# A change to a kernel

A Trainium2 kernel in raw Bass. Each change is traced through the code before it is run; then its result is given, and at the end why.

## The inputs

From the reference program:

~~~python
kernel_name = 'mk_xattn_ffn_d1_seqx_r8_439aa6'
~~~

The reference program's inputs, by name, type and shape:

~~~text
x: float32 [8, 256, 128]
ctx_1024: float32 [8, 512, 128]
L0_xattn_Wq: float32 [128, 128]
L0_xattn_Wk: float32 [128, 128]
L0_xattn_Wv: float32 [128, 128]
L0_xattn_Wo: float32 [128, 128]
L0_ffn_Wg: float32 [8, 128]
L0_ffn_ln_scale: float32 [8, 128]
L0_ffn_ln_bias: float32 [8, 128]
L0_ffn_W1: float32 [8, 128, 32]
L0_ffn_b1: float32 [8, 32]
L0_ffn_W2: float32 [8, 32, 128]
L0_ffn_b2: float32 [8, 128]
~~~

## The kernel

This version passes the check below. Parts that the changes do not touch are left out, as marked.

~~~python
import concourse.bass as bass
from concourse import mybir
from contextlib import ExitStack
F32 = mybir.dt.float32
BF16 = mybir.dt.bfloat16
ALU = mybir.AluOpType
ACT = mybir.ActivationFunctionType
AX = mybir.AxisListType
P = 128
HEADS = 16
LN_EPS = 1e-5
PARTS = 3
GH = 4
DVE_BANKS = 4
def cross_attention_moe(nc, x, ctx, Wq, Wk, Wv, Wo, Wg, ln_scale, ln_bias, W1, b1, W2, b2, out):
    B, N, D = x.shape
    L = ctx.shape[1]
    C = D // HEADS
    NB, LB = N // P, L // P
    GROUPS = HEADS // GH
    BANKS = GH * LB // 2
    KROWS = PARTS * PARTS * C
    TERM = PARTS * C
    E, H = b1.shape
    EH = E * H
    HB = EH // P
    T = B * NB
    SCALE = float(D) ** -0.5
    RING = DVE_BANKS
    LASTG = B * GROUPS
    HALF = HEADS // 2
    LOADS = PARTS + 1
    k_parts_dram = nc.dram_tensor("k_parts_dram", [PARTS, P, L], BF16, kind="Internal").ap()
    q_parts_dram = nc.dram_tensor("q_parts_dram", [PARTS, PARTS, P, N], BF16, kind="Internal").ap()
    with ExitStack() as stack:
        def sb(name, shape, dt=F32):
            return stack.enter_context(nc.sbuf_tensor(name, shape, dt))
        def bank(name):
            return stack.enter_context(nc.psum_tensor(name, [P, 512], F32))
        def sem(name):
            return stack.enter_context(nc.semaphore(name))
        ident = sb("ident", [P, P])
        ident_bf = sb("ident_bf", [P, P], BF16)
# ... lines 44 to 46 left out
        x2_all = sb("x2_all", [P, B, NB, D])
# ... lines 48 to 54 left out
        zero = sb("zero", [P, 1])
# ... lines 56 to 76 left out
        wg_t = sb("wg_t", [P, E])
# ... lines 78 to 80 left out
        w1_s = sb("w1_s", [P, E, H])
# ... lines 82 to 89 left out
        own_bias = sb("own_bias", [P, HB, E])
        bias_sum = sb("bias_sum", [P, HB])
        hid_bias = sb("hid_bias", [P, HB])
        xh = sb("xh", [P, 4, D])
        xh_t = sb("xh_t", [P, 2, 512])
        logits = sb("logits", [P, 4, E])
        top = sb("top", [P, 4])
        first = sb("first", [P, 4, E])
        ftop = sb("ftop", [P, 4])
        order = sb("order", [P, E])
        onehot = sb("onehot", [P, 2, 4, PARTS, E], BF16)
        hid = sb("hid", [P, 2, HB, 512])
        hid_m = sb("hid_m", [P, 2, HB, 512])
        mask_bf = sb("mask_bf", [PARTS * E, 2, 512], BF16)
        expand = sb("expand", [E, HB, P], BF16)
        stats2 = sb("stats2", [P, NB, 6])
        mean_var2 = sb("mean_var2", [P, NB, 2])
        f_tmp = sb("f_tmp", [P, 6, NB])
        ffn_scale = sb("ffn_scale", [P, B, NB])
        ffn_mean = sb("ffn_mean", [P, B, NB])
        y_sb = sb("y_sb", [P, 2, 4, D])
        S = [bank(f"scores{i}") for i in range(RING)]
        O = bank("o_acc")
        TB = bank("transposes")
        PB = bank("projections")
        M = bank("mixed")
# ... lines 116 to 125 left out
                "k_split q_split k_parts_ready q_parts_ready k_stored q_stored half0_loaded half1_loaded "
                "scores_ready max_ready exps_done recip_ready v_hat_ready pv_done o_copied o_transposed "
                "den_ready o_normed o_t_transposed o_t_copied wo_projected x2_ready").split()]
        (f_small, xh_ready, xh_transposed, xh_t_ready, hid_projected, gelu_done,
         logits_projected, logits_copied, top_done, first_done, ftop_done, onehot_ready, masks_projected, mask_t_ready,
         hid_masked, y_projected, y_ready, y_stored0, y_stored1, w1_scaled, bias_projected, bias_masked, bias_summed,
         hid_bias_ready, b2_stage, b2_split_ready, b2_parts_loaded) = [
            sem(n) for n in (
                "f_small xh_ready xh_transposed xh_t_ready hid_projected gelu_done "
                "logits_projected logits_copied top_done first_done ftop_done onehot_ready masks_projected mask_t_ready "
                "hid_masked y_projected y_ready y_stored0 y_stored1 w1_scaled bias_projected bias_masked bias_summed "
                "hid_bias_ready b2_stage b2_split_ready b2_parts_loaded").split()]
        half_loaded = (half0_loaded, half1_loaded)
        y_stored = (y_stored0, y_stored1)
        def need(eng, semaphore, value):
            if not isinstance(value, int) or value > 0:
                eng.wait_ge(semaphore, value)
        AHEAD = 3
        PV_AT = ((1, 6), (2, 0), (2, 1), (2, 3))
        LOOPS = B - 2
        SMALL = 8
        def schedule(eng, step, before=None):
            for G in range(AHEAD):
                if G == 2 and before is not None:
                    before()
                step(G, 0, G)
            with eng.Fori(0, LOOPS) as r:
                for i in range(AHEAD, AHEAD + GROUPS):
                    step(r * GROUPS + i, r + i // GROUPS, i % GROUPS)
            for G in range(LOOPS * GROUPS + AHEAD, LASTG):
                step(G, G // GROUPS, G % GROUPS)
        def finish_with(front, back, eng, step):
            step(LASTG, B, 0)
            front(0)
            step(LASTG + 1, B, 1)
            front(1)
            step(LASTG + 2, B, 2)
            back(0)
            for c in range(2, T // 4):
                front(c)
                back(c - 1)
            back(T // 4 - 1)
        def stages_next(G):
            return not isinstance(G, int) or G // GROUPS + 1 < B
        def norms_ahead(G):
            return not isinstance(G, int) or G // GROUPS + 2 < B
        def finishes(G):
            return not isinstance(G, int) or G >= GROUPS
        def live(G):
            return not isinstance(G, int) or 0 <= G < LASTG
        def split(eng, full, rest, parts, stage_done, ready, b):
            zeros = zero[0:full.shape[0], :].to_broadcast([full.shape[0], full.shape[1]])
            eng.tensor_tensor(parts[:, 0, :], full[:, :], zeros, ALU.add).then_inc(stage_done, 1)
            eng.wait_ge(stage_done, 3 * b + 1)
            eng.tensor_tensor(rest[:, :], full[:, :], parts[:, 0, :], ALU.subtract).then_inc(stage_done, 1)
            eng.wait_ge(stage_done, 3 * b + 2)
            eng.tensor_tensor(parts[:, 1, :], rest[:, :], zeros, ALU.add).then_inc(stage_done, 1)
            eng.wait_ge(stage_done, 3 * b + 3)
            eng.tensor_tensor(parts[:, 2, :], rest[:, :], parts[:, 1, :], ALU.subtract).then_inc(ready, 1)
        block = stack.enter_context(nc.Block())
        @block.sync
        def _(sp):
            def load_ctx(b):
                sp.dma_start(ctx_in[:, :, :], ctx[b].rearrange("(k p) d -> p k d", p=P)).then_inc(ctx_loaded, 16)
            def heads_of(half):
                return slice(half * HALF, (half + 1) * HALF)
            def load_k(half):
                kd = k_parts_dram.rearrange("b (c h) l -> (b c) h l", h=HEADS)[:, heads_of(half), :]
                for a in range(PARTS):
                    sp.dma_start(k_stack[a * TERM:(a + 1) * TERM, heads_of(half), :], kd).then_inc(half_loaded[half], 16)
            def load_q(half):
                qd = q_parts_dram.rearrange("a b (c h) n -> (a b c) h n", h=HEADS)[:, heads_of(half), :]
                sp.dma_start(q_stack[0:KROWS, heads_of(half), :], qd).then_inc(half_loaded[half], 16)
            def store_k(b):
                sp.wait_ge(k_parts_ready, b + 1)
                sp.dma_start(k_parts_dram.rearrange("b p l -> p b l"), k_parts[:, :, :]).then_inc(k_stored, 16)
                sp.wait_ge(k_stored, (b + 1) * 16)
            def store_q(b):
                sp.wait_ge(q_parts_ready, b + 1)
                for t in range(PARTS):
                    sp.dma_start(q_parts_dram[:, t].rearrange("a p n -> p a n"), q_parts[:, :, :]).then_inc(q_stored, 16)
                sp.wait_ge(q_stored, (b + 1) * 16 * PARTS)
# ... lines 208 to 221 left out
            with nc.allow_non_contiguous_dma(reason="small weights"):
# ... lines 223 to 225 left out
                sp.dma_start(w1_raw[:, :, :], W1.rearrange("e d h -> d e h")).then_inc(small_loaded, 16)
                sp.dma_start(b1_col[:, :], b1.rearrange("(a e) h -> (e h) a", a=HB)).then_inc(small_loaded, 16)
            sp.dma_start(w2_sb[:, :, :], W2.rearrange("(a e) h d -> (e h) a d", a=HB)).then_inc(small_loaded, 16)
            sp.dma_start(b2_sb[:, :], b2).then_inc(small_loaded, 16)
            def batch(b, more):
# ... lines 231 to 234 left out
                store_k(b + 1)
                sp.wait_ge(scores_ready, (b * GROUPS + 2) * BANKS)
                load_k(0)
                store_q(b + 1)
                load_q(0)
                sp.wait_ge(scores_ready, (b * GROUPS + 4) * BANKS)
                load_k(1)
                load_q(1)
# ... lines 243 to 245 left out
            sp.wait_ge(b2_split_ready, 1)
            for a in range(PARTS):
                sp.dma_start(b2_parts[a * E:(a + 1) * E, :], b2_split[:, a, :]).then_inc(b2_parts_loaded, 16)
            for c in range(T // 4):
                sp.wait_ge(y_ready, c + 1)
                sp.dma_start(out[2 * c:2 * c + 2].rearrange("b (s p) d -> p (b s) d", p=P),
                             y_sb[:, c % 2, :, :]).then_inc(y_stored[c % 2], 16)
# ... lines 253 to 255 left out
        def _(pool):
# ... lines 257 to 263 left out
            pool.memset(eps[:, :], LN_EPS).then_inc(consts_ready, 1)
            pool.memset(zero[:, :], 0.0).then_inc(consts_ready, 1)
            pool.wait_ge(consts_ready, 3)
            def make_rstd(b):
                pool.wait_ge(moments_ready, 2 * (b + 1))
                need(pool, xn_ready, b)
                pool.tensor_tensor(rstd[:, :], mean_var[:, :, 1], eps[:, :], ALU.add).then_inc(eps_added, 1)
                pool.wait_ge(eps_added, b + 1)
                pool.tensor_tensor(rstd[:, :], rstd[:, :], minus_half[:, 0:NB], ALU.pow).then_inc(rstd_ready, 1)
            def split_k(b):
                pool.wait_ge(k_copied, b + 1)
                need(pool, k_stored, 16 * b)
                split(pool, kf, k_rest, k_parts, k_split, k_parts_ready, b)
            def split_q(b):
                pool.wait_ge(q_copied, b + 1)
                need(pool, q_stored, 16 * PARTS * b)
                split(pool, qf, q_rest, q_parts, q_split, q_parts_ready, b)
            def make_v_hat(G, b, g):
                pool.wait_ge(recip_ready, G + 1)
                pool.wait_ge(v_copied, b + 1)
                slot = g
                pool.tensor_tensor(
                    v_hat[:, slot, :, :, 0:C + 1],
                    v_ones[:, :, GH * g:GH * g + GH, :].rearrange("p l h c -> p h l c"),
                    recip_sum[:, slot, :].rearrange("p (h l) -> p h l", h=GH).unsqueeze(3)
                    .to_broadcast([P, GH, LB, C + 1]),
                    ALU.mult).then_inc(v_hat_ready, 1)
            def x_norm(b):
                pool.tensor_tensor(xm[:, :, :], x_all[:, b, :, :],
                                   mean_var[:, :, 0:1].to_broadcast([P, NB, D]), ALU.subtract).then_inc(mean_taken, 1)
                pool.wait_ge(mean_taken, b - 1)
                pool.tensor_tensor(xn[:, :, :], xm[:, :, :], rstd[:, :].unsqueeze(2).to_broadcast([P, NB, D]),
                                   ALU.mult).then_inc(xn_ready, 1)
            make_rstd(0)
            pool.memset(v_ones[:, :, :, :], 1.0).then_inc(v_filled, 1)
# ... lines 299 to 303 left out
            pool.memset(own[:, :, :], 1.0).then_inc(filled, 1)
            pool.memset(expand[:, :, :], 1.0).then_inc(filled, 1)
            pool.wait_ge(filled, 4)
            pool.affine_select(out=own[:, :, :], in_=own[:, :, :], compare_op=ALU.is_ge, fill=0.0, base=0,
                               pattern=[[P, HB], [-H, E]], channel_multiplier=1).then_inc(filled, 1)
            pool.affine_select(out=expand[:, :, :], in_=expand[:, :, :], compare_op=ALU.is_ge, fill=0.0, base=0,
                               pattern=[[P, HB], [1, P]], channel_multiplier=-H).then_inc(filled, 1)
            pool.wait_ge(filled, 6)
            pool.affine_select(out=own[:, :, :], in_=own[:, :, :], compare_op=ALU.is_ge, fill=0.0, base=H - 1,
                               pattern=[[-P, HB], [H, E]], channel_multiplier=-1).then_inc(ffn_consts, 1)
            pool.affine_select(out=expand[:, :, :], in_=expand[:, :, :], compare_op=ALU.is_ge, fill=0.0, base=H - 1,
                               pattern=[[-P, HB], [-1, P]], channel_multiplier=H).then_inc(ffn_consts, 1)
            pool.wait_ge(v_filled, 2)
            def ffn_norm(b):
                mean, var = mean_var2[:, :, 0], mean_var2[:, :, 1]
                pool.wait_ge(moments2_ready, 2 * (b + 1))
                half = minus_half[:, 0:NB]
                done = b * SMALL
                def chained(out, in0, in1, op):
                    nonlocal done
                    done = done + 1
                    pool.tensor_tensor(out, in0, in1, op).then_inc(f_small, 1)
                    pool.wait_ge(f_small, done)
                zeros = zero[:, :].to_broadcast([P, NB])
                chained(f_tmp[:, 0, :], var, eps[:, :], ALU.add)
                chained(f_tmp[:, 1, :], f_tmp[:, 0, :], half, ALU.pow)
                chained(f_tmp[:, 2, :], f_tmp[:, 1, :], f_tmp[:, 1, :], ALU.mult)
                chained(f_tmp[:, 3, :], f_tmp[:, 2, :], var, ALU.mult)
                chained(f_tmp[:, 4, :], f_tmp[:, 3, :], eps[:, :], ALU.add)
                chained(f_tmp[:, 5, :], f_tmp[:, 4, :], half, ALU.pow)
                chained(ffn_scale[:, b, :], f_tmp[:, 5, :], f_tmp[:, 1, :], ALU.mult)
                chained(ffn_mean[:, b, :], mean, zeros, ALU.add)
            def step(G, b, g):
                if live(G - 1):
                    make_v_hat(G - 1, b - 1 if g == 0 else b, (g - 1) % GROUPS)
                if g == 1 and stages_next(G):
                    split_k(b + 1)
                if g == 2:
                    if stages_next(G):
                        split_q(b + 1)
                    if finishes(G):
                        ffn_norm(b - 1)
                if g == 3 and norms_ahead(G):
                    pool.wait_ge(xn_transposed, b + 2)
                    make_rstd(b + 2)
                    x_norm(b + 2)
            def split_b2():
                pool.wait_ge(small_loaded, 7 * 16)
                split(pool, b2_sb, b2_rest, b2_split, b2_stage, b2_split_ready, 0)
            schedule(pool, step, split_b2)
            for G in range(LASTG, LASTG + AHEAD):
                step(G, B, G % GROUPS)
        @block.vector
        def _(dve):
            def x_stats(b):
                if isinstance(b, int) and b == 0:
                    dve.wait_ge(x0_loaded, 16)
                else:
                    dve.wait_ge(x_rest_loaded, 16 * (B - 1))
                    dve.wait_ge(xn_ready, b)
                for s in range(NB):
                    dve.bn_stats(stats[:, s, :], x_all[:, b, s, :]).then_inc(stats_done, 1)
            def x_moments():
                for s in range(NB):
                    dve.bn_aggr(mean_var[:, s, :], stats[:, s, :]).then_inc(moments_ready, 1)
# ... lines 369 to 376 left out
            def copy_ctx_t(b):
                dve.wait_ge(ctx_transposed, b + 1)
                need(dve, v_projected, b)
                dve.tensor_copy(ctx_t[:, :], TB[:, :]).then_inc(ctx_t_ready, 1)
            def copy_k(b):
                dve.wait_ge(k_projected, b + 1)
                need(dve, k_parts_ready, b)
                dve.tensor_copy(kf[:, :], PB[:, :]).then_inc(k_copied, 1)
            def copy_xn_t(b):
                dve.wait_ge(xn_transposed, b + 1)
                need(dve, q_projected, b)
                dve.tensor_copy(xn_t[:, :], TB[:, 0:N]).then_inc(xn_t_ready, 1)
            def copy_q(b):
                dve.wait_ge(q_projected, b + 1)
                need(dve, q_parts_ready, b)
                dve.tensor_scalar(qf[:, :], PB[:, 0:N], SCALE, None, ALU.mult).then_inc(q_copied, 1)
            def copy_v(b):
                dve.wait_ge(v_projected, b + 1)
                need(dve, v_hat_ready, b * GROUPS)
                dve.tensor_copy(v_ones[:, :, :, 0:C],
                                PB[:, :].rearrange("p (l h c) -> p l h c", l=LB, h=HEADS)).then_inc(v_copied, 1)
# ... lines 398 to 420 left out
            def step(G, b, g):
                for k in range(BANKS):
                    if live(G):
                        if g == 3 and k == 3 and norms_ahead(G):
                            dve.wait_ge(stats_done, (b + 3) * NB)
                        if g == 2 and k == 6 and finishes(G):
                            dve.wait_ge(x2_ready, b)
                        if g == 2 and k == 7 and finishes(G):
                            dve.wait_ge(stats2_done, b * NB)
                        dve.wait_ge(scores_ready, G * BANKS + k + 1)
                        dve.tensor_reduce(neg_max[:, k, :], S[k % RING][:, :].rearrange("p (j n) -> p j n", j=2),
                                          AX.X, ALU.max, negate=True).then_inc(max_ready, 1)
                    if k == 4 and live(G - 2):
                        dve.wait_ge(pv_done, G - 1)
                        need(dve, o_transposed, G - 2)
                        dve.tensor_copy(o_sb[:, :], O[:, 0:N]).then_inc(o_copied, 1)
                    if k == 7 and live(G - 2):
# ... lines 438 to 444 left out
                        dve.tensor_tensor(
                            o_n[:, :, g2 * GH * C:(g2 + 1) * GH * C].rearrange("p s (h c) -> p s h c", h=GH),
                            o_view[:, :, :, 0:C],
                            recip_den[:, :, :].unsqueeze(3).to_broadcast([P, NB, GH, C]),
                            ALU.mult).then_inc(o_normed, 1)
                    if k == 3 and live(G - 1):
                        slot = (g - 1) % GROUPS
                        dve.wait_ge(exps_done, G * BANKS)
                        dve.reciprocal(recip_sum[:, slot, :], row_sum[:, slot, :]).then_inc(recip_ready, 1)
                    if g == 0 and live(G):
# ... lines 455 to 470 left out
                    if g == 2 and finishes(G):
                            if k == 2:
                                dve.wait_ge(o_t_transposed, b)
                                dve.tensor_copy(o_t[:, :], TB[:, 0:N]).then_inc(o_t_copied, 1)
                            if k == 5:
                                dve.wait_ge(wo_projected, b)
                                dve.tensor_tensor(x2_all[:, b - 1, :, :], x_all[:, b - 1, :, :],
                                                  TB[:, 0:N].rearrange("p (s d) -> p s d", s=NB),
                                                  ALU.add).then_inc(x2_ready, 1)
                            if k == 6:
                                if not live(G):
                                    dve.wait_ge(x2_ready, b)
                                for s in range(NB):
                                    dve.bn_stats(stats2[:, s, :], x2_all[:, b - 1, s, :]).then_inc(stats2_done, 1)
                            if k == 7:
                                if not live(G):
                                    dve.wait_ge(stats2_done, b * NB)
                                for s in range(NB):
                                    dve.bn_aggr(mean_var2[:, s, :], stats2[:, s, :]).then_inc(moments2_ready, 1)
            def ffn_weights():
                dve.wait_ge(small_loaded, 7 * 16)
                dve.wait_ge(ffn_consts, E + 2)
                dve.tensor_tensor(w1_s[:, :, :], w1_raw[:, :, :], scale_t[:, :].unsqueeze(2).to_broadcast([P, E, H]),
                                  ALU.mult).then_inc(w1_scaled, 1)
                dve.wait_ge(bias_projected, 1)
                dve.tensor_tensor(own_bias[:, :, :], own[:, :, :],
                                  M[:, 0:HB * E].rearrange("p (a e) -> p a e", a=HB), ALU.mult).then_inc(bias_masked, 1)
                dve.wait_ge(bias_masked, 1)
                dve.tensor_reduce(bias_sum[:, :], own_bias[:, :, :], AX.X, ALU.add).then_inc(bias_summed, 1)
                dve.wait_ge(bias_summed, 1)
                dve.tensor_tensor(hid_bias[:, :], bias_sum[:, :], b1_col[:, :], ALU.add).then_inc(hid_bias_ready, 1)
            x2_tiles = x2_all[:, :, :, :].rearrange("p b s d -> p (b s) d")
            def front(c):
                dve.wait_ge(f_small, SMALL * 2 * (c + 1))
                need(dve, xh_transposed, c)
                for s in range(4):
                    t = 4 * c + s
                    ins = dve.tensor_scalar(xh[:, s, :], x2_tiles[:, t, :], ffn_mean[:, t // NB, t % NB:t % NB + 1],
                                            ffn_scale[:, t // NB, t % NB:t % NB + 1], ALU.subtract, ALU.mult)
                ins.then_inc(xh_ready, 1)
                dve.wait_ge(logits_projected, c + 1)
                dve.tensor_copy(logits[:, :, :], S[2][:, 0:4 * E].rearrange("p (s e) -> p s e", s=4)).then_inc(logits_copied, 1)
                dve.wait_ge(logits_copied, c + 1)
                dve.tensor_reduce(top[:, :], logits[:, :, :], AX.X, ALU.max).then_inc(top_done, 1)
                dve.wait_ge(top_done, c + 1)
                dve.tensor_tensor(first[:, :, :], logits[:, :, :], top[:, :].unsqueeze(2).to_broadcast([P, 4, E]),
                                  ALU.is_equal).then_inc(first_done, 1)
                dve.wait_ge(first_done, 2 * c + 1)
                dve.tensor_tensor(first[:, :, :], first[:, :, :], order[:, :].unsqueeze(1).to_broadcast([P, 4, E]),
                                  ALU.mult).then_inc(first_done, 1)
                dve.wait_ge(first_done, 2 * c + 2)
                dve.tensor_reduce(ftop[:, :], first[:, :, :], AX.X, ALU.max).then_inc(ftop_done, 1)
                dve.wait_ge(ftop_done, c + 1)
                need(dve, masks_projected, 3 * c - 5)
                dve.tensor_tensor(onehot[:, c % 2, :, :, :],
                                  first[:, :, :].unsqueeze(2).to_broadcast([P, 4, PARTS, E]),
                                  ftop[:, :].unsqueeze(2).unsqueeze(3).to_broadcast([P, 4, PARTS, E]),
                                  ALU.is_equal).then_inc(onehot_ready, 1)
            def back(c):
                for a in range(HB):
                    dve.wait_ge(masks_projected, 3 * c + a + 2)
                    dve.wait_ge(gelu_done, 2 * c + a + 1)
                    dve.tensor_tensor(hid_m[:, c % 2, a, :], hid[:, c % 2, a, :], (S[2], S[3])[a][:, :],
                                      ALU.mult).then_inc(hid_masked, 1)
                dve.wait_ge(y_projected, c + 1)
                need(dve, y_stored[c % 2], 16 * (c // 2))
                dve.tensor_tensor(y_sb[:, c % 2, :, :], x2_tiles[:, 4 * c:4 * c + 4, :],
                                  PB[:, :].rearrange("p (s d) -> p s d", s=4), ALU.add).then_inc(y_ready, 1)
            schedule(dve, step, ffn_weights)
            finish_with(front, back, dve, step)
        @block.scalar
        def _(act):
            def step(G, b, g):
                if not live(G):
                    return
                slot = g
                for k in range(BANKS):
                    act.wait_ge(max_ready, G * BANKS + k + 1)
                    for j in range(2):
                        hq, lb = k // 2, 2 * (k % 2) + j
                        i = hq * LB + lb
                        ins = act.activation(expd[:, slot, hq, lb, :], S[k % RING][:, j * N:(j + 1) * N], ACT.Exp,
                                             bias=neg_max[:, k, j:j + 1], scale=1.0,
                                             accum_out=row_sum[:, slot, i:i + 1])
                    ins.then_inc(exps_done, 1)
            schedule(act, step)
            def front(c):
                act.wait_ge(xh_transposed, c + 1)
                need(act, hid_projected, 2 * (c - 1))
                act.activation(xh_t[:, c % 2, :], TB[:, :], ACT.Copy).then_inc(xh_t_ready, 1)
                need(act, hid_masked, 2 * (c - 1))
                act.wait_ge(hid_bias_ready, 1)
                for a in range(HB):
                    act.wait_ge(hid_projected, 2 * c + a + 1)
                    act.activation(hid[:, c % 2, a, :], S[a][:, :], ACT.Gelu, bias=hid_bias[:, a:a + 1],
                                   scale=1.0).then_inc(gelu_done, 1)
            def back(c):
                act.wait_ge(masks_projected, 3 * c + 1)
                need(act, y_projected, c - 1)
                act.activation(mask_bf[:, c % 2, :], S[3][0:PARTS * E, :], ACT.Copy).then_inc(mask_t_ready, 1)
            finish_with(front, back, act, step)
        @block.tensor
        def _(pe):
            def transpose(o, i):
                return pe.transpose(o, i, ident[:, :])
            def transpose_weights():
                pe.wait_ge(w_loaded, 16 * 4)
                for i in range(4):
                    transpose(M[:, i * D:(i + 1) * D], w_in[:, i, :]).then_inc(w_transposed, 1)
            def transpose_ctx(b):
                pe.wait_ge(ctx_loaded, 16 * (b + 1))
                need(pe, xn_t_ready, b)
                for k in range(LB):
                    ins = transpose(TB[:, k * P:(k + 1) * P], ctx_in[:, k, :])
                ins.then_inc(ctx_transposed, 1)
# ... lines 586 to 592 left out
            def transpose_xn(b):
                pe.wait_ge(xn_ready, b + 1)
                pe.wait_ge(ctx_t_ready, b + 1)
                for s in range(NB):
                    ins = transpose(TB[:, s * P:(s + 1) * P], xn[:, s, :])
                ins.then_inc(xn_transposed, 1)
            def project_q(b):
                pe.wait_ge(xn_t_ready, b + 1)
                pe.wait_ge(k_copied, b + 1)
                pe.matmul(PB[:, 0:N], w_t[:, 0, :], xn_t[:, :], start=True, stop=True).then_inc(q_projected, 1)
# ... lines 603 to 676 left out
                                            tile_position=(0, 32 * hq))
                        if lb == LB - 1:
                            ins.then_inc(pv_done, 1)
            def ffn_weights():
                pe.wait_ge(small_loaded, 7 * 16)
                for a in range(HB):
                    ins = pe.matmul(M[:, a * E:(a + 1) * E],
                                    w1_raw[:, a * (E // HB):(a + 1) * (E // HB), :].rearrange("p e h -> p (e h)"),
                                    bias_t[:, :], start=True, stop=True)
                ins.then_inc(bias_projected, 1)
                pe.wait_ge(bias_masked, 1)
            def front(c):
                if c == 0:
                    pe.wait_ge(exps_done, LASTG * BANKS)
                    pe.wait_ge(w1_scaled, 1)
                pe.wait_ge(xh_ready, c + 1)
                need(pe, xh_t_ready, c)
                if c > 2:
                    pe.wait_ge(x2_ready, B)
                for s in range(4):
                    ins = transpose(TB[:, s * P:(s + 1) * P], xh[:, s, :])
                ins.then_inc(xh_transposed, 1)
                pe.wait_ge(xh_t_ready, c + 1)
                need(pe, hid_masked, 2 * (c - 1))
                for s in range(4):
                    ins = pe.matmul(S[2][:, s * E:(s + 1) * E], xh_t[:, c % 2, s * P:(s + 1) * P], wg_t[:, :],
                                    start=True, stop=True)
                ins.then_inc(logits_projected, 1)
                need(pe, gelu_done, 2 * c)
                for a in range(HB):
                    w1_a = w1_s[:, a * (E // HB):(a + 1) * (E // HB), :].rearrange("p e h -> p (e h)")
                    pe.matmul(S[a][:, :], w1_a, xh_t[:, c % 2, :], start=True, stop=True).then_inc(hid_projected, 1)
            def back(c):
                pe.wait_ge(onehot_ready, c + 1)
                need(pe, hid_masked, 2 * c)
                for s in range(4):
                    ins = pe.matmul(S[3][0:PARTS * E, s * P:(s + 1) * P], onehot[:, c % 2, s, :, :].rearrange("p a e -> p (a e)"), ident_bf[:, :],
                                    start=True, stop=True)
                ins.then_inc(masks_projected, 1)
                pe.wait_ge(mask_t_ready, c + 1)
                if c + 1 < T // 4:
                    pe.wait_ge(logits_copied, c + 2)
                for a in range(HB):
                    pe.matmul((S[2], S[3])[a][:, :], expand[0:E, a, :], mask_bf[0:E, c % 2, :],
                              start=True, stop=True).then_inc(masks_projected, 1)
                need(pe, y_ready, c)
                pe.wait_ge(b2_parts_loaded, 16 * PARTS)
                for a in range(HB):
                    pe.wait_ge(hid_masked, 2 * c + a + 1)
                for s in range(4):
                    o = PB[:, s * D:(s + 1) * D]
                    for a in range(HB):
                        pe.matmul(o, hid_m[:, c % 2, a, s * P:(s + 1) * P], w2_sb[:, a, :], start=(a == 0), stop=False)
                    ins = pe.matmul(o, mask_bf[0:PARTS * E, c % 2, s * P:(s + 1) * P], b2_parts[0:PARTS * E, :],
                                    start=False, stop=True)
                ins.then_inc(y_projected, 1)
            schedule(pe, step, ffn_weights)
            finish_with(front, back, pe, step)
_INS = ["x", "ctx_1024", "L0_xattn_Wq", "L0_xattn_Wk", "L0_xattn_Wv", "L0_xattn_Wo", "L0_ffn_Wg",
        "L0_ffn_ln_scale", "L0_ffn_ln_bias", "L0_ffn_W1", "L0_ffn_b1", "L0_ffn_W2", "L0_ffn_b2"]
def kernel(**inputs):
    import numpy as _np
    import concourse.bacc as _bacc
    from concourse import mybir as _mybir
    from concourse.bass_utils import run_bass_kernel_spmd as _run
    nc = _bacc.Bacc("TRN2", target_bir_lowering=False, num_devices=1)
    arrays, args = {}, []
    for name in _INS:
        a = _np.ascontiguousarray(inputs[name])
        arrays[f"in_{name}"] = a
        args.append(nc.dram_tensor(f"in_{name}", a.shape, _mybir.dt.from_np(a.dtype), kind="ExternalInput").ap())
    x = arrays["in_x"]
    args.append(nc.dram_tensor("out_0", x.shape, _mybir.dt.from_np(x.dtype), kind="ExternalOutput").ap())
    cross_attention_moe(nc, *args)
    r = _run(nc, [arrays], core_ids=[0])
    return r.results[0]["out_0"]
~~~

## The check

Each version is built for the chip and then run in the instruction-level simulator with its race detector on. The run must end, and the outputs must be finite and agree with the reference within bounds. A version can fail by a data race, a semaphore race, a deadlock, NaN or inf, wrong values, a read of memory that it has not written, or a refusal by the build. The simulator fills memory that was never written with NaN and refuses most reads of bytes that still belong to an earlier tile.

## Change 1, to the kernel above

~~~diff
--- before.py
+++ after.py
@@ -25,6 +25,7 @@
     EH = E * H
     HB = EH // P
     T = B * NB
+    CHUNKS = T // 4
     SCALE = float(D) ** -0.5
     RING = DVE_BANKS
     LASTG = B * GROUPS
@@ -90,14 +91,14 @@
         own_bias = sb("own_bias", [P, HB, E])
         bias_sum = sb("bias_sum", [P, HB])
         hid_bias = sb("hid_bias", [P, HB])
-        xh = sb("xh", [P, 4, D])
-        xh_t = sb("xh_t", [P, 2, 512])
+        xh = sb("xh", [P, B, NB, D])
+        xh_t = sb("xh_t", [P, CHUNKS, 512])
         logits = sb("logits", [P, 4, E])
         top = sb("top", [P, 4])
         first = sb("first", [P, 4, E])
         ftop = sb("ftop", [P, 4])
         order = sb("order", [P, E])
-        onehot = sb("onehot", [P, 2, 4, PARTS, E], BF16)
+        onehot = sb("onehot", [P, CHUNKS, 4, PARTS, E], BF16)
         hid = sb("hid", [P, 2, HB, 512])
         hid_m = sb("hid_m", [P, 2, HB, 512])
         mask_bf = sb("mask_bf", [PARTS * E, 2, 512], BF16)
@@ -105,8 +106,7 @@
         stats2 = sb("stats2", [P, NB, 6])
         mean_var2 = sb("mean_var2", [P, NB, 2])
         f_tmp = sb("f_tmp", [P, 6, NB])
-        ffn_scale = sb("ffn_scale", [P, B, NB])
-        ffn_mean = sb("ffn_mean", [P, B, NB])
+        x2m = sb("x2m", [P, NB, D])
         y_sb = sb("y_sb", [P, 2, 4, D])
         S = [bank(f"scores{i}") for i in range(RING)]
         O = bank("o_acc")
@@ -126,13 +126,13 @@
                 "k_split q_split k_parts_ready q_parts_ready k_stored q_stored half0_loaded half1_loaded "
                 "scores_ready max_ready exps_done recip_ready v_hat_ready pv_done o_copied o_transposed "
                 "den_ready o_normed o_t_transposed o_t_copied wo_projected x2_ready").split()]
-        (f_small, xh_ready, xh_transposed, xh_t_ready, hid_projected, gelu_done,
-         logits_projected, logits_copied, top_done, first_done, ftop_done, onehot_ready, masks_projected, mask_t_ready,
+        (f_small, x2_centred, xh_ready, xh_transposed, xh_t_ready, hid_projected, gelu_done,
+         logits_projected, logits_copied, top_done, first_done, ftop_done, onehot_ready, mask_transposed, masks_projected, mask_t_ready,
          hid_masked, y_projected, y_ready, y_stored0, y_stored1, w1_scaled, bias_projected, bias_masked, bias_summed,
          hid_bias_ready, b2_stage, b2_split_ready, b2_parts_loaded) = [
             sem(n) for n in (
-                "f_small xh_ready xh_transposed xh_t_ready hid_projected gelu_done "
-                "logits_projected logits_copied top_done first_done ftop_done onehot_ready masks_projected mask_t_ready "
+                "f_small x2_centred xh_ready xh_transposed xh_t_ready hid_projected gelu_done "
+                "logits_projected logits_copied top_done first_done ftop_done onehot_ready mask_transposed masks_projected mask_t_ready "
                 "hid_masked y_projected y_ready y_stored0 y_stored1 w1_scaled bias_projected bias_masked bias_summed "
                 "hid_bias_ready b2_stage b2_split_ready b2_parts_loaded").split()]
         half_loaded = (half0_loaded, half1_loaded)
@@ -143,7 +143,7 @@
         AHEAD = 3
         PV_AT = ((1, 6), (2, 0), (2, 1), (2, 3))
         LOOPS = B - 2
-        SMALL = 8
+        SMALL = 7
         def schedule(eng, step, before=None):
             for G in range(AHEAD):
                 if G == 2 and before is not None:
@@ -152,19 +152,8 @@
             with eng.Fori(0, LOOPS) as r:
                 for i in range(AHEAD, AHEAD + GROUPS):
                     step(r * GROUPS + i, r + i // GROUPS, i % GROUPS)
-            for G in range(LOOPS * GROUPS + AHEAD, LASTG):
+            for G in range(LOOPS * GROUPS + AHEAD, LASTG + AHEAD):
                 step(G, G // GROUPS, G % GROUPS)
-        def finish_with(front, back, eng, step):
-            step(LASTG, B, 0)
-            front(0)
-            step(LASTG + 1, B, 1)
-            front(1)
-            step(LASTG + 2, B, 2)
-            back(0)
-            for c in range(2, T // 4):
-                front(c)
-                back(c - 1)
-            back(T // 4 - 1)
         def stages_next(G):
             return not isinstance(G, int) or G // GROUPS + 1 < B
         def norms_ahead(G):
@@ -246,7 +235,7 @@
             sp.wait_ge(b2_split_ready, 1)
             for a in range(PARTS):
                 sp.dma_start(b2_parts[a * E:(a + 1) * E, :], b2_split[:, a, :]).then_inc(b2_parts_loaded, 16)
-            for c in range(T // 4):
+            for c in range(CHUNKS):
                 sp.wait_ge(y_ready, c + 1)
                 sp.dma_start(out[2 * c:2 * c + 2].rearrange("b (s p) d -> p (b s) d", p=P),
                              y_sb[:, c % 2, :, :]).then_inc(y_stored[c % 2], 16)
@@ -315,7 +304,7 @@
                                pattern=[[-P, HB], [-1, P]], channel_multiplier=H).then_inc(ffn_consts, 1)
             pool.wait_ge(v_filled, 2)
             def ffn_norm(b):
-                mean, var = mean_var2[:, :, 0], mean_var2[:, :, 1]
+                mean, var = mean_var2[:, :, 0:1], mean_var2[:, :, 1]
                 pool.wait_ge(moments2_ready, 2 * (b + 1))
                 half = minus_half[:, 0:NB]
                 done = b * SMALL
@@ -324,15 +313,18 @@
                     done = done + 1
                     pool.tensor_tensor(out, in0, in1, op).then_inc(f_small, 1)
                     pool.wait_ge(f_small, done)
-                zeros = zero[:, :].to_broadcast([P, NB])
                 chained(f_tmp[:, 0, :], var, eps[:, :], ALU.add)
                 chained(f_tmp[:, 1, :], f_tmp[:, 0, :], half, ALU.pow)
                 chained(f_tmp[:, 2, :], f_tmp[:, 1, :], f_tmp[:, 1, :], ALU.mult)
                 chained(f_tmp[:, 3, :], f_tmp[:, 2, :], var, ALU.mult)
                 chained(f_tmp[:, 4, :], f_tmp[:, 3, :], eps[:, :], ALU.add)
                 chained(f_tmp[:, 5, :], f_tmp[:, 4, :], half, ALU.pow)
-                chained(ffn_scale[:, b, :], f_tmp[:, 5, :], f_tmp[:, 1, :], ALU.mult)
-                chained(ffn_mean[:, b, :], mean, zeros, ALU.add)
+                chained(f_tmp[:, 2, :], f_tmp[:, 5, :], f_tmp[:, 1, :], ALU.mult)
+                pool.tensor_tensor(x2m[:, :, :], x2_all[:, b, :, :], mean.to_broadcast([P, NB, D]),
+                                   ALU.subtract).then_inc(x2_centred, 1)
+                pool.wait_ge(x2_centred, b + 1)
+                pool.tensor_tensor(xh[:, b, :, :], x2m[:, :, :],
+                                   f_tmp[:, 2, :].unsqueeze(2).to_broadcast([P, NB, D]), ALU.mult).then_inc(xh_ready, 1)
             def step(G, b, g):
                 if live(G - 1):
                     make_v_hat(G - 1, b - 1 if g == 0 else b, (g - 1) % GROUPS)
@@ -351,8 +343,6 @@
                 pool.wait_ge(small_loaded, 7 * 16)
                 split(pool, b2_sb, b2_rest, b2_split, b2_stage, b2_split_ready, 0)
             schedule(pool, step, split_b2)
-            for G in range(LASTG, LASTG + AHEAD):
-                step(G, B, G % GROUPS)
         @block.vector
         def _(dve):
             def x_stats(b):
@@ -425,6 +415,7 @@
                             dve.wait_ge(stats_done, (b + 3) * NB)
                         if g == 2 and k == 6 and finishes(G):
                             dve.wait_ge(x2_ready, b)
+                            need(dve, xh_ready, b - 1)
                         if g == 2 and k == 7 and finishes(G):
                             dve.wait_ge(stats2_done, b * NB)
                         dve.wait_ge(scores_ready, G * BANKS + k + 1)
@@ -487,6 +478,8 @@
                                     dve.wait_ge(stats2_done, b * NB)
                                 for s in range(NB):
                                     dve.bn_aggr(mean_var2[:, s, :], stats2[:, s, :]).then_inc(moments2_ready, 1)
+                    if isinstance(G, int):
+                        ffn_step(G, k)
             def ffn_weights():
                 dve.wait_ge(small_loaded, 7 * 16)
                 dve.wait_ge(ffn_consts, E + 2)
@@ -500,16 +493,12 @@
                 dve.wait_ge(bias_summed, 1)
                 dve.tensor_tensor(hid_bias[:, :], bias_sum[:, :], b1_col[:, :], ALU.add).then_inc(hid_bias_ready, 1)
             x2_tiles = x2_all[:, :, :, :].rearrange("p b s d -> p (b s) d")
-            def front(c):
-                dve.wait_ge(f_small, SMALL * 2 * (c + 1))
-                need(dve, xh_transposed, c)
-                for s in range(4):
-                    t = 4 * c + s
-                    ins = dve.tensor_scalar(xh[:, s, :], x2_tiles[:, t, :], ffn_mean[:, t // NB, t % NB:t % NB + 1],
-                                            ffn_scale[:, t // NB, t % NB:t % NB + 1], ALU.subtract, ALU.mult)
-                ins.then_inc(xh_ready, 1)
+            def copy_xh_t(c):
+                dve.wait_ge(xh_transposed, c + 1)
+                dve.tensor_copy(xh_t[:, c, :], TB[:, :]).then_inc(xh_t_ready, 1)
+            def route(c):
                 dve.wait_ge(logits_projected, c + 1)
-                dve.tensor_copy(logits[:, :, :], S[2][:, 0:4 * E].rearrange("p (s e) -> p s e", s=4)).then_inc(logits_copied, 1)
+                dve.tensor_copy(logits[:, :, :], PB[:, 0:4 * E].rearrange("p (s e) -> p s e", s=4)).then_inc(logits_copied, 1)
                 dve.wait_ge(logits_copied, c + 1)
                 dve.tensor_reduce(top[:, :], logits[:, :, :], AX.X, ALU.max).then_inc(top_done, 1)
                 dve.wait_ge(top_done, c + 1)
@@ -521,23 +510,48 @@
                 dve.wait_ge(first_done, 2 * c + 2)
                 dve.tensor_reduce(ftop[:, :], first[:, :, :], AX.X, ALU.max).then_inc(ftop_done, 1)
                 dve.wait_ge(ftop_done, c + 1)
-                need(dve, masks_projected, 3 * c - 5)
-                dve.tensor_tensor(onehot[:, c % 2, :, :, :],
+                dve.tensor_tensor(onehot[:, c, :, :, :],
                                   first[:, :, :].unsqueeze(2).to_broadcast([P, 4, PARTS, E]),
                                   ftop[:, :].unsqueeze(2).unsqueeze(3).to_broadcast([P, 4, PARTS, E]),
                                   ALU.is_equal).then_inc(onehot_ready, 1)
-            def back(c):
+            def mask_hidden(c):
                 for a in range(HB):
-                    dve.wait_ge(masks_projected, 3 * c + a + 2)
-                    dve.wait_ge(gelu_done, 2 * c + a + 1)
-                    dve.tensor_tensor(hid_m[:, c % 2, a, :], hid[:, c % 2, a, :], (S[2], S[3])[a][:, :],
+                    dve.wait_ge(masks_projected, HB * c + a + 1)
+                    dve.wait_ge(gelu_done, HB * c + a + 1)
+                    need(dve, y_projected, c - 1)
+                    dve.tensor_tensor(hid_m[:, c % 2, a, :], hid[:, c % 2, a, :], S[2 + a][:, :],
                                       ALU.mult).then_inc(hid_masked, 1)
+            def finish(c):
                 dve.wait_ge(y_projected, c + 1)
                 need(dve, y_stored[c % 2], 16 * (c // 2))
                 dve.tensor_tensor(y_sb[:, c % 2, :, :], x2_tiles[:, 4 * c:4 * c + 4, :],
                                   PB[:, :].rearrange("p (s d) -> p s d", s=4), ALU.add).then_inc(y_ready, 1)
+            def ffn_step(G, k):
+                if (G, k) == (LASTG - 4, 7):
+                    copy_xh_t(0)
+                if (G, k) == (LASTG - 3, 3):
+                    route(0)
+                if (G, k) == (LASTG - 3, 5):
+                    copy_xh_t(1)
+                if (G, k) == (LASTG - 2, 1):
+                    route(1)
+                if (G, k) == (LASTG - 1, 0):
+                    copy_xh_t(2)
+                if (G, k) == (LASTG - 1, 4):
+                    route(2)
+                if (G, k) == (LASTG + 1, 6):
+                    mask_hidden(0)
+                if (G, k) == (LASTG + 2, 3):
+                    mask_hidden(1)
             schedule(dve, step, ffn_weights)
-            finish_with(front, back, dve, step)
+            finish(0)
+            copy_xh_t(3)
+            route(3)
+            finish(1)
+            mask_hidden(2)
+            finish(2)
+            mask_hidden(3)
+            finish(3)
         @block.scalar
         def _(act):
             def step(G, b, g):
@@ -554,21 +568,20 @@
                                              accum_out=row_sum[:, slot, i:i + 1])
                     ins.then_inc(exps_done, 1)
             schedule(act, step)
-            def front(c):
-                act.wait_ge(xh_transposed, c + 1)
-                need(act, hid_projected, 2 * (c - 1))
-                act.activation(xh_t[:, c % 2, :], TB[:, :], ACT.Copy).then_inc(xh_t_ready, 1)
-                need(act, hid_masked, 2 * (c - 1))
-                act.wait_ge(hid_bias_ready, 1)
+            def copy_mask(c):
+                act.wait_ge(mask_transposed, c + 1)
+                need(act, y_projected, c - 1)
+                act.activation(mask_bf[:, c % 2, :], TB[0:PARTS * E, :], ACT.Copy).then_inc(mask_t_ready, 1)
+            def gelu(c):
+                need(act, hid_masked, HB * (c - 1))
                 for a in range(HB):
-                    act.wait_ge(hid_projected, 2 * c + a + 1)
+                    act.wait_ge(hid_projected, HB * c + a + 1)
                     act.activation(hid[:, c % 2, a, :], S[a][:, :], ACT.Gelu, bias=hid_bias[:, a:a + 1],
                                    scale=1.0).then_inc(gelu_done, 1)
-            def back(c):
-                act.wait_ge(masks_projected, 3 * c + 1)
-                need(act, y_projected, c - 1)
-                act.activation(mask_bf[:, c % 2, :], S[3][0:PARTS * E, :], ACT.Copy).then_inc(mask_t_ready, 1)
-            finish_with(front, back, act, step)
+            act.wait_ge(hid_bias_ready, 1)
+            for c in range(CHUNKS):
+                copy_mask(c)
+                gelu(c)
         @block.tensor
         def _(pe):
             def transpose(o, i):
@@ -677,6 +690,8 @@
                                             tile_position=(0, 32 * hq))
                         if lb == LB - 1:
                             ins.then_inc(pv_done, 1)
+                    if isinstance(G, int):
+                        ffn_step(G, k)
             def ffn_weights():
                 pe.wait_ge(small_loaded, 7 * 16)
                 for a in range(HB):
@@ -685,44 +700,62 @@
                                     bias_t[:, :], start=True, stop=True)
                 ins.then_inc(bias_projected, 1)
                 pe.wait_ge(bias_masked, 1)
-            def front(c):
+            def transpose_xh(c):
+                pe.wait_ge(xh_ready, 2 * (c + 1))
+                need(pe, xh_t_ready, c)
+                if c == 2:
+                    pe.wait_ge(x2_ready, B - 1)
+                if c == 3:
+                    pe.wait_ge(x2_ready, B)
+                    pe.wait_ge(mask_t_ready, 2)
+                for s in range(4):
+                    ins = transpose(TB[:, s * P:(s + 1) * P], xh[:, (4 * c + s) // NB, (4 * c + s) % NB, :])
+                ins.then_inc(xh_transposed, 1)
+            def project_logits(c):
+                pe.wait_ge(xh_t_ready, c + 1)
+                need(pe, logits_copied, c)
+                if c == 0:
+                    pe.wait_ge(v_copied, B)
+                if c == 3:
+                    pe.wait_ge(y_ready, 1)
+                for s in range(4):
+                    ins = pe.matmul(PB[:, s * E:(s + 1) * E], xh_t[:, c, s * P:(s + 1) * P], wg_t[:, :],
+                                    start=True, stop=True)
+                ins.then_inc(logits_projected, 1)
+            def hidden(c):
+                pe.wait_ge(xh_t_ready, c + 1)
+                if c == 0:
+                    pe.wait_ge(w1_scaled, 1)
+                for a in range(HB):
+                    if c == 0:
+                        pe.wait_ge(exps_done, LASTG * BANKS - RING + a + 1)
+                    need(pe, gelu_done, HB * (c - 1) + a + 1)
+                    w1_a = w1_s[:, a * (E // HB):(a + 1) * (E // HB), :].rearrange("p e h -> p (e h)")
+                    pe.matmul(S[a][:, :], w1_a, xh_t[:, c, :], start=True, stop=True).then_inc(hid_projected, 1)
+            def transpose_mask(c):
+                pe.wait_ge(onehot_ready, c + 1)
+                pe.wait_ge(xh_t_ready, min(c + 2, CHUNKS) if c > 0 else 3)
+                need(pe, mask_t_ready, c)
+                for s in range(4):
+                    ins = pe.matmul(TB[0:PARTS * E, s * P:(s + 1) * P],
+                                    onehot[:, c, s, :, :].rearrange("p a e -> p (a e)"), ident_bf[:, :],
+                                    start=True, stop=True)
+                ins.then_inc(mask_transposed, 1)
+            def expand_mask(c):
+                pe.wait_ge(mask_t_ready, c + 1)
                 if c == 0:
                     pe.wait_ge(exps_done, LASTG * BANKS)
-                    pe.wait_ge(w1_scaled, 1)
-                pe.wait_ge(xh_ready, c + 1)
-                need(pe, xh_t_ready, c)
-                if c > 2:
-                    pe.wait_ge(x2_ready, B)
-                for s in range(4):
-                    ins = transpose(TB[:, s * P:(s + 1) * P], xh[:, s, :])
-                ins.then_inc(xh_transposed, 1)
-                pe.wait_ge(xh_t_ready, c + 1)
-                need(pe, hid_masked, 2 * (c - 1))
-                for s in range(4):
-                    ins = pe.matmul(S[2][:, s * E:(s + 1) * E], xh_t[:, c % 2, s * P:(s + 1) * P], wg_t[:, :],
-                                    start=True, stop=True)
-                ins.then_inc(logits_projected, 1)
-                need(pe, gelu_done, 2 * c)
                 for a in range(HB):
-                    w1_a = w1_s[:, a * (E // HB):(a + 1) * (E // HB), :].rearrange("p e h -> p (e h)")
-                    pe.matmul(S[a][:, :], w1_a, xh_t[:, c % 2, :], start=True, stop=True).then_inc(hid_projected, 1)
-            def back(c):
-                pe.wait_ge(onehot_ready, c + 1)
-                need(pe, hid_masked, 2 * c)
-                for s in range(4):
-                    ins = pe.matmul(S[3][0:PARTS * E, s * P:(s + 1) * P], onehot[:, c % 2, s, :, :].rearrange("p a e -> p (a e)"), ident_bf[:, :],
-                                    start=True, stop=True)
-                ins.then_inc(masks_projected, 1)
-                pe.wait_ge(mask_t_ready, c + 1)
-                if c + 1 < T // 4:
-                    pe.wait_ge(logits_copied, c + 2)
+                    need(pe, hid_masked, HB * (c - 1) + a + 1)
+                    pe.matmul(S[2 + a][:, :], expand[0:E, a, :], mask_bf[0:E, c % 2, :],
+                              start=True, stop=True).then_inc(masks_projected, 1)
+            def down(c):
+                need(pe, y_ready, c)
+                pe.wait_ge(logits_copied, 3 if c == 0 else CHUNKS)
+                if c == 0:
+                    pe.wait_ge(b2_parts_loaded, 16 * PARTS)
                 for a in range(HB):
-                    pe.matmul((S[2], S[3])[a][:, :], expand[0:E, a, :], mask_bf[0:E, c % 2, :],
-                              start=True, stop=True).then_inc(masks_projected, 1)
-                need(pe, y_ready, c)
-                pe.wait_ge(b2_parts_loaded, 16 * PARTS)
-                for a in range(HB):
-                    pe.wait_ge(hid_masked, 2 * c + a + 1)
+                    pe.wait_ge(hid_masked, HB * c + a + 1)
                 for s in range(4):
                     o = PB[:, s * D:(s + 1) * D]
                     for a in range(HB):
@@ -730,8 +763,46 @@
                     ins = pe.matmul(o, mask_bf[0:PARTS * E, c % 2, s * P:(s + 1) * P], b2_parts[0:PARTS * E, :],
                                     start=False, stop=True)
                 ins.then_inc(y_projected, 1)
+            def ffn_step(G, k):
+                if (G, k) == (LASTG - 4, 5):
+                    transpose_xh(0)
+                if (G, k) == (LASTG - 3, 1):
+                    project_logits(0)
+                if (G, k) == (LASTG - 3, 3):
+                    transpose_xh(1)
+                if (G, k) == (LASTG - 3, 7):
+                    project_logits(1)
+                if (G, k) == (LASTG - 2, 7):
+                    transpose_xh(2)
+                if (G, k) == (LASTG - 1, 2):
+                    project_logits(2)
+                if (G, k) == (LASTG - 1, 7):
+                    transpose_mask(0)
+                if (G, k) == (LASTG, 0):
+                    hidden(0)
+                if (G, k) == (LASTG, 7):
+                    expand_mask(0)
+                if (G, k) == (LASTG + 1, 3):
+                    hidden(1)
+                    transpose_mask(1)
+                if (G, k) == (LASTG + 2, 0):
+                    down(0)
+                    pe.wait_ge(mask_t_ready, 2)
+                if (G, k) == (LASTG + 2, 1):
+                    expand_mask(1)
+                if (G, k) == (LASTG + 2, 3):
+                    hidden(2)
             schedule(pe, step, ffn_weights)
-            finish_with(front, back, pe, step)
+            transpose_xh(3)
+            project_logits(3)
+            down(1)
+            transpose_mask(2)
+            expand_mask(2)
+            hidden(3)
+            transpose_mask(3)
+            down(2)
+            expand_mask(3)
+            down(3)
 _INS = ["x", "ctx_1024", "L0_xattn_Wq", "L0_xattn_Wk", "L0_xattn_Wv", "L0_xattn_Wo", "L0_ffn_Wg",
         "L0_ffn_ln_scale", "L0_ffn_ln_bias", "L0_ffn_W1", "L0_ffn_b1", "L0_ffn_W2", "L0_ffn_b2"]
 def kernel(**inputs):
~~~

### Trace

1. Inventory of the diff.
   - `CHUNKS = T // 4`; `xh` goes to `[P, B, NB, D]`, `xh_t` and `onehot` to CHUNKS slots; `x2m` is added; `ffn_scale` and `ffn_mean` go.
   - New semaphores `x2_centred` and `mask_transposed`; `SMALL` 8 to 7.
   - `schedule` now runs to LASTG + AHEAD; `finish_with` and the Pool tail loop go.
   - Pool `ffn_norm` makes `xh` itself.
   - DVE: wait on `xh_ready` at g == 2, k == 6; `ffn_step`; `copy_xh_t`, `route` (logits from PB), `mask_hidden`, `finish`.
   - ACT: `copy_mask` (from TB), `gelu`.
   - PE: logits to PB, mask transpose to TB, hidden to S[0..1], expand to S[2..3], output to PB.

2. Sizes. PB holds 4·D = 512, so D = 128. The literal `copy_xh_t(3)` with `out[2*c:2*c+2]` gives NB = 2, B = 8, T = 16, CHUNKS = 4. LB = 4, BANKS = 8, LASTG = 32, HB = 2. SBUF growth is 6144 + 4096 + 1024 bytes plus a small `onehot` part, about 11 KiB; a full total cannot be formed from the printed lines. PSUM stays at 8 banks.

3. Schedule. The loop covers G = 3..26; the static groups after it are 27..34. Every `ffn_step` key (28..34) is therefore an int. Steps 32..34 get b = 8, as the old calls did. ACT returns on non-live G, so it goes straight to its chunk loop. `ffn_step` is defined before `schedule` is called on both engines.

4. Pool `ffn_norm`. The seven `chained` calls match SMALL = 7. `f_tmp[:, 2, :]` is rewritten after its reader (call 4) was waited for. The subtract into `x2m` is waited through `x2_centred >= b + 1` before the multiply reads it. Operands are SBUF fp32 broadcasts of the form used in the existing norm. Does the next batch overwrite `x2m` or `f_tmp` under the multiply? Seven completed Pool instructions precede the next `x2m` write, and `f_tmp[2]` is written only after later Pool completions; the Trainium skill states strict FIFO for GpSimd, and each core serves its own partitions in elementwise work. No hole appears.

5. Can DVE overwrite `mean_var2` while Pool reads the mean? Live groups wait `xh_ready >= b - 1` at k == 6, which covers `ffn_norm(b - 2)`. G = 34 is not live, so that line is skipped. There, DVE at (33,4) waited `pv_done >= 32`, which needs `v_hat` of group 31, made in Pool step 32 after `x2_centred >= 7` was waited in step 30. The read is finished. At b = 7 the wait is `xh_ready >= 6`, produced by Pool step 26, so it cannot block.

6. TB in the early part.
   - PE (28,5) `transpose_xh(0)` has no explicit TB guard. `project_q(7)` waits `xn_t_ready >= 8` in the preceding batch (SP stores those q parts ahead), and the batch 5 residual read at DVE (26,5) lies before the max and exp counts that PE must see by then.
   - DVE (28,7) copies; PE (29,3) waits `xh_t_ready >= 1`; DVE (29,5) copies again.
   - The batch 6 output transpose at G = 30 needs the last `o_normed`, which DVE issues at (29,7), after that copy.
   - PE (30,7) waits `x2_ready >= 7`, from DVE (30,5); DVE (31,0) copies.
   - PE (31,7) `transpose_mask(0)` waits `xh_t_ready >= 3` and `onehot_ready >= 1`.

7. TB in the tail. PE (33,3) `transpose_mask(1)` waits `mask_t_ready >= 1`. At the end of (34,0) PE waits `mask_t_ready >= 2` before the batch 7 output transpose. The line issuing that transpose is left out; DVE consumes it at k == 2, consistent with k = 1, but its exact place is not shown. `transpose_xh(3)` waits `x2_ready >= 8` and `mask_t_ready >= 2`. `transpose_mask(2)` waits `xh_t_ready >= 4`, and `transpose_mask(3)` waits `mask_t_ready >= 3`. All readers are covered.

8. PB. `project_logits(0)` waits `v_copied >= 8`; chunks 1 and 2 wait `logits_copied` 1 and 2; `down(0)` waits 3; `project_logits(3)` waits `y_ready >= 1`; `down(1)` waits `logits_copied >= 4` and `y_ready >= 1`; `down(2)` and `down(3)` wait `y_ready` 2 and 3. Closed.

9. S banks. `hidden(0)` waits `exps_done` 253 and 254, exactly the exps of (31,4) and (31,5), the last users of S[0] and S[1]. `expand_mask(0)` waits 256. Later hidden calls wait `gelu_done` 2(c-1)+a+1, later expands `hid_masked` 2(c-1)+a+1. These name the same bank's previous reader.

10. SBUF slots modulo 2. `mask_bf` at c = 2 waits `y_projected >= 1`, at c = 3, 2. `hid` at c = 2 waits `hid_masked >= 2`. `hid_m` at c = 2 waits `y_projected >= 1`. `y_sb` at c = 2 waits `y_stored[0] >= 16`. Per-chunk `xh`, `xh_t` and `onehot` need no reuse wait, which accounts for the removed ones.

11. Deadlock, early part. PE (29,1) needs DVE (28,7), whose scores precede it. DVE (29,3) `route(0)` needs PE (29,1). PE (29,7) needs DVE (29,5) and (29,3). DVE (30,1) needs PE (29,7). DVE (31,0) needs PE (30,7), which needs DVE (30,5). PE (31,2) needs DVE (31,0); DVE (31,4) needs PE (31,2). No cycle.

12. Deadlock, tail. ACT `copy_mask(0)` needs PE (31,7); `gelu(0)` needs PE (32,0); PE (32,7) needs `mask_t_ready` 1; PE (33,3) needs `gelu_done` 2. DVE (33,6) needs `masks_projected` 2. PE (34,0) needs `hid_masked` 2, then ACT's second mask. PE (34,1) expands; DVE (34,3) masks chunk 1; PE (34,3) needs `gelu_done` 3 and 4. Pool `ffn_norm(7)` needs DVE (34,7), and PE then meets `xh_ready` 8.
   After the schedule: DVE `finish(0)` and `copy_xh_t(3)` against PE `transpose_xh(3)` and `project_logits(3)`; `route(3)`; `down(1)` with `hid_masked` 3 and 4; mask 2, `gelu(2)`, `hidden(3)` with `gelu_done` 5 and 6; `down(2)` after `mask_hidden(2)`; `expand_mask(3)` with `hid_masked` 5 and 6; `down(3)` after `finish(2)`. Every wait is met by an earlier instruction.

13. Values. Chunk c uses batches 2c and 2c + 1, and `transpose_xh` waits `xh_ready >= 2(c+1)`. Indices `(4*c + s) // NB` and `% NB` match `x2_tiles`. The scale is the same product, stored in `f_tmp[2]`. `masks_projected` now counts only expands, consistent with HB·c+a+1.

14. Weighing. No fault was found. The riskiest access is the shared TB bank around G = 34, closed on the PE queue by `pe.wait_ge(mask_t_ready, 2)`, subject to the undisplayed placement of the output transpose. The skipped `xh_ready` wait at G = 34 is closed by `pv_done`. The forecast is a pass.

Verdict before the run: it passes the check (chance of passing: 82 in 100).

### Result

The version passed the check.

## Why change 1 passed

A near version failed with a data race:

~~~text
PsumBankConflict: PSUM bank conflict (core 0): PE WRITE(transposes) and the earlier Activation READ(transposes) both use PSUM bank 5, partitions 0-31, and nothing orders them: the earlier instruction is Activation instruction #516 and engine PE is only synchronized with Activation instructions through #515.
Prior Instruction I-1482 : ACT Activation wait:S[mask_transposed]>=2 out=[dt.bfloat16@mask_bf_set+512:[[1024, 24], [1, 512]]] in=[dt.float32@transposes_set:[[512, 24], [1, 512]], 0, 1, 0] func=ActivationFunctionType.Copy  update:S[mask_t_ready]++1
[cut]
~~~

From that version to this one:

~~~diff
--- before.py
+++ after.py
@@ -788,4 +788,5 @@
                 if (G, k) == (LASTG + 2, 0):
                     down(0)
+                    pe.wait_ge(mask_t_ready, 2)
                 if (G, k) == (LASTG + 2, 1):
                     expand_mask(1)
~~~

The change moves the mask transposes into TB: `transpose_mask` writes `TB[0:PARTS * E, ...]` and `copy_mask` reads it on ACT, where the old code used `S[3]`. TB also serves the attention output of the last batch during the last step, G = 34. There DVE waits for `o_t_transposed` at k == 2, so PE must write TB before that.

`transpose_mask(1)` is issued at G = 33, k = 3. The next PE write to TB must follow ACT's `copy_mask(1)`. `expand_mask(1)` waits `mask_t_ready` >= 2, but `ffn_step(G, k)` stands at the end of the loop body, so a write inside k = 1 comes before that wait. The line `pe.wait_ge(mask_t_ready, 2)` after `down(0)` at k = 0 puts the wait ahead of it.

The near version lacks only this line. Its message names a PE write and ACT's read of `transposes`, with `wait:S[mask_transposed]>=2`, which is `copy_mask(1)`, and says PE is synchronized only through #515. #516 is the one missing completion. The PE instruction is cut off; it is likely the output transpose, whose line is not printed.

The deciding rule comes from the message and agrees with the Trainium skill's page on PSUM: two engines on one bank and quadrant must be ordered, since the chip raises a collision when they access it at the same time. Neither version's chip run is shown (not run).

The trace in hindsight. The forecast was right. Step 7 decided it: it put the wait for `mask_t_ready` 2 at the end of (34,0), ahead of the output transpose, and step 14 named that line as the guard of the riskiest access. Step 6 on `project_q(7)` and the output transpose, step 7 on the transpose's place, and step 5 on PV needing the last `v_hat` rest on left-out lines. The pass settles these doubts for the simulator's checks only. The near version's message supports step 7: without the wait, PE wrote TB with ACT's second mask read unordered.

To carry over. When a change moves a short-lived result into a PSUM bank that another phase still writes, find the next write to that bank on the producing engine and check that the wait for the last reader is issued before it, not merely in the same step after it.
